# A change to a kernel

A Trainium2 kernel in raw Bass. Each change is traced through the code before it is run; then its result is given, and at the end why.

## The inputs

The reference program's inputs, by name, type and shape:

~~~text
x: float32 [8, 128, 128]
ctx_1024: float32 [8, 120, 128]
L0_attn_Wqkv: float32 [384, 128]
L0_attn_Wg: float32 [16, 128]
L0_attn_bg: float32 [16]
L0_attn_Wb: float32 [16, 128]
L0_attn_bb: float32 [16]
L0_attn_Wout: float32 [128, 128]
L0_xattn_Wq: float32 [128, 128]
L0_xattn_bq: float32 [128]
L0_xattn_Wk: float32 [128, 128]
L0_xattn_bk: float32 [128]
L0_xattn_Wv: float32 [128, 128]
L0_xattn_bv: float32 [128]
L0_xattn_Wo: float32 [128, 128]
L0_xattn_bo: float32 [128]
L0_ffn_W1: float32 [128, 512]
L0_ffn_b1: float32 [512]
L0_ffn_quantum_phases: float32 [512]
L0_ffn_quantum_weights_real: float32 [512]
L0_ffn_quantum_weights_imag: float32 [512]
L0_ffn_W2: float32 [512, 128]
L0_ffn_b2: float32 [128]
L1_attn_W_in: float32 [128, 512]
L1_attn_b_in: float32 [512]
L1_attn_W_x: float32 [256, 32]
L1_attn_b_x: float32 [32]
L1_attn_W_dt: float32 [256, 256]
L1_attn_b_dt: float32 [256]
L1_attn_W_out: float32 [256, 128]
L1_attn_b_out: float32 [128]
L1_attn_A_log: float32 [256, 16]
L1_attn_D_param: float32 [256]
L1_xattn_gamma_media: float32 [128]
L1_xattn_beta_media: float32 [128]
L1_xattn_gamma_lat: float32 [128]
L1_xattn_beta_lat: float32 [128]
L1_xattn_Wq: float32 [128, 1024]
L1_xattn_bq: float32 [1024]
L1_xattn_Wkv: float32 [128, 2048]
L1_xattn_bkv: float32 [2048]
L1_xattn_Wo: float32 [1024, 128]
L1_xattn_bo: float32 [128]
L1_ffn_W_r: float32 [128, 128]
L1_ffn_W_k: float32 [128, 128]
L1_ffn_W_v: float32 [128, 128]
L1_ffn_mu_r: float32 [128]
L1_ffn_mu_k: float32 [128]
~~~

## The kernel

This version passes the check below. Parts that the changes do not touch are left out, as marked.

~~~python
from contextlib import ExitStack
import numpy as np
import concourse.bass as bass
from concourse import mybir
F32 = mybir.dt.float32
BF16 = mybir.dt.bfloat16
ALU = mybir.AluOpType
ACT = mybir.ActivationFunctionType
AX = mybir.AxisListType
P = 128
B, T, D = 8, 128, 128
BT = B * T
HB = B // 2
# ... lines 14 to 17 left out
TC = 120
NM = TC // 16
NK = NM * 16
FF = 512
NF = FF // P
DI = 256
NH = DI // P
# ... lines 25 to 29 left out
PI_F = float(np.nextafter(np.float32(np.pi), np.float32(0)))
ROUND = 1.5 * 2.0 ** 23
# ... lines 32 to 57 left out
def columns(pack):
    at, out = 0, {}
# ... lines 60 to 63 left out
def decoder(nc, first, x, early, context, fold, late, rows, out):
    with ExitStack() as ctx:
        sems = {}
        def S(name):
            name = RIDES[name][0] if name in RIDES else name
            if name not in sems:
                sems[name] = ctx.enter_context(nc.semaphore(name))
            return sems[name]
# ... lines 72 to 81 left out
        def W(name):
            pack, at, w = where[name]
            return tiles[pack][:, at:at + w]
        row_in = sb("rows_in", [P, len(ROWS), D])
        pick = sb("pick_wide", [3 * 2 * NS, NS, P], BF16)
        ident = W("ident")
        xrow = sb("xrow", [P, 2, B, D])
        xres = sb("xres", [P, B, D])
        xcol = sb("xcol", [P, B, T])
# ... lines 91 to 96 left out
        fold_vo = sb("fold_vo", [P, XH, D])
# ... lines 98 to 117 left out
        def normed(n, k=B):
            if n in (4, 7):
                return 3 * B + k + (HB if n == 7 else 0) + (HB if k > HB else 0)
            if n == 5 and k > HB or n == 6 and k <= HB:
                return 5 * B + HB + k
            return {1: 0, 2: B, 3: 2 * B, 5: 5 * B, 6: 6 * B}[n] + k
# ... lines 124 to 132 left out
        def bank(k, n=1):
            return ps[:, k * BANK:(k + n) * BANK]
# ... lines 135 to 138 left out
        A = Arena()
# ... lines 140 to 142 left out
        A.at = 0
        sub_t = A(NC * 2 * DH * C)
        solved = A.at
        A.at = 0
        u_terms = A(2 * C * DH * (DH + 1)).rearrange("p (n i t j) -> p n i t j", n=2, t=C, i=DH)
        s_terms = A(2 * DH * DH * (C + 1)).rearrange("p (n i j t) -> p n i j t", n=2, i=DH, j=DH)
        A.at = max(A.at, solved)
# ... lines 150 to 153 left out
        A.at = end
# ... lines 155 to 169 left out
        NR = NC // 2
# ... lines 171 to 185 left out
        A = Arena()
# ... lines 187 to 193 left out
        A = Arena()
# ... lines 195 to 197 left out
        dtu = A(NH * BT).rearrange("p (n t) -> p n t", n=NH)
# ... lines 199 to 213 left out
        s3_ang = arena[:, hist_at:hist_at + NF * BT].rearrange("p (n t) -> p n t", n=NF)
        s3_t = c_wide.rearrange("p n t -> p (n t)").rearrange("p (n t) -> p n t", n=2)
# ... lines 216 to 279 left out
        def _(sp):
# ... lines 281 to 297 left out
            for b, end in PARTS:
                sp.wait_ge(S("normed"), normed(6, end))
                sp.dma_start(out[b:end].rearrange("b t c -> t b c"), xrow[:, 0, b:end]).then_inc(S("stored"), 16)
            sp.wait_ge(S("stored"), len(PARTS) * 16)
        @block.vector
        def _(ve):
# ... lines 304 to 309 left out
            def then(ins):
                step(ins)
                join()
            tt, stt, ts = nc.vector.tensor_tensor, nc.vector.scalar_tensor_tensor, nc.vector.tensor_scalar
            def landed(n, g, k):
                ve.wait_ge(S("projected"), (n - 1) * B + (g + 1) * HB)
                statistics(half(g), landing(g, k))
                ts(veps[:, g * HB:(g + 1) * HB], mv[:, g * HB:(g + 1) * HB, 1], EPS, None, ALU.add).then_inc(S("var"), 1)
# ... lines 318 to 325 left out
            def sbuf_rows(n):
                return {b: xrow[:, n % 2, b] for b in range(B)}
# ... lines 328 to 334 left out
            def norm_finish(n, part, batches, src, dst):
                ve.wait_ge(S("rstd"), halves(n, part))
                for b in batches:
                    ts(dst[:, b], src[b], mv[:, b, 0:1], rstd[:, b:b + 1],
                       ALU.subtract, ALU.mult).then_inc(S("normed"), 1)
                ve.wait_ge(S("normed"), normed(n, batches[-1] + 1))
# ... lines 341 to 353 left out
            ts(cveps[0:TC], cmv[0:TC, :, 1], EPS, None, ALU.add).then_inc(S("ctx_var"), 1)
            for n in range(2):
# ... lines 356 to 358 left out
                nc.vector.tensor_reduce(norm2[n], square[:, n * T * DH:(n + 1) * T * DH].rearrange("p (t j) -> p t j", j=DH),
                                        AX.X, ALU.add).then_inc(S("square_sum"), 1)
                ve.wait_ge(S("square_sum"), n + 1)
                ts(norm2[n], norm2[n], 1e-24, None, ALU.max).then_inc(S("floored"), 1)
            for n, dst in ((0, K), (1, Q)):
                h = slice(n * T, (n + 1) * T)
                if n:
                    ve.wait_ge(*after("ctx_root", 1))
                    then(nc.vector.reciprocal(crstd[0:TC], crstd[0:TC]))
                    stt(cmean_rstd[0:TC], cmv[0:TC, :, 0], -1.0, crstd[0:TC], ALU.mult, ALU.mult).then_inc(S("ctx_rstd"), 1)
# ... lines 369 to 383 left out
            at, rows_k = 0, []
            for t in range(1, C):
                n = NC * t * DH
                rows_k.append(gram_k[:, at:at + n].rearrange("p (c i j) -> p c i j", i=t, j=DH))
                at += n
# ... lines 389 to 391 left out
            for t in range(1, C):
                step(nc.vector.tensor_reduce(low[:, :, t, 0:t], rows_k[t - 1], AX.X, ALU.add))
# ... lines 394 to 413 left out
            rows_i = [slice(0, DH // 2), slice(DH // 2, DH)]
            HI = DH // 2
            for c in range(NC):
# ... lines 417 to 421 left out
                if c:
# ... lines 423 to 428 left out
                    for g, h in enumerate(rows_i):
                        half_join(g)
                        nc.vector.tensor_reduce(U[:, c, h], ut[:, h], AX.X, ALU.add).then_inc(S("u_ready"), 1)
                if c + 1 < NC:
# ... lines 433 to 438 left out
                    for g, h in enumerate(rows_i):
                        half_join(g)
                        nc.vector.tensor_reduce(state[:, c + 1, h], st[:, h], AX.X, ALU.add).then_inc(S("state_ready"), 1)
# ... lines 442 to 448 left out
            step(nc.vector.tensor_reduce(parts[:, 0], prod_s[:, :, c % NR].rearrange("p j t i -> p t i j"), AX.X, ALU.add))
            join()
            then(nc.vector.tensor_reduce(parts[:, 1], prod_a[:, :, c % NR].rearrange("p j t i -> p t i j"), AX.X, ALU.add))
            tt(osb.rearrange("p (i t) -> p t i", i=DH)[:, c * C:], parts[:, 0], parts[:, 1], ALU.add).then_inc(S("osb_last"), 1)
            def key_rows(n):
                ve.wait_ge(S("key0_mm"), n + 1)
                stt(key0[:, n * HB:(n + 1) * HB],
                    bank(n)[:, 0:HB * TC].rearrange("p (b t) -> p b t", b=HB)[:, :, 0:NK], W("bk0"),
                    W("mask_k").unsqueeze(1).to_broadcast([P, HB, NK]), ALU.add, ALU.mult).then_inc(S("key0"), 1)
# ... lines 458 to 463 left out
            def normal(n, g, k):
                norm_finish(n, g, half(g), landing(g, k), xrow[:, n % 2])
# ... lines 466 to 482 left out
            def shifted(g):
                h = slice(g * HB, (g + 1) * HB)
# ... lines 485 to 487 left out
                tt(s2e[:, h], sc.rearrange("p b (m h) -> p b m h", h=H), by_head(s2m, g),
                   ALU.subtract).then_inc(S("score0_shift"), 1)
            def probabilities(g):
                h = slice(g * HB, (g + 1) * HB)
                ve.wait_ge(S("exp0"), g + 1)
                then(nc.vector.tensor_reduce(s2d[:, h], s2e[:, h].rearrange("p b m h -> p b h m"), AX.X, ALU.add))
# ... lines 494 to 502 left out
            normal(2, 1, 3)
            def fraction(k):
                ve.wait_ge(S("angle"), 2 * (k + 1))
                if k >= 2:
                    ve.wait_ge(S("fraction"), k - 1)
                whole, turns = s3_t[:, k % 2], s3_ang[:, k]
                then(ts(whole, turns, ROUND, None, ALU.add))
                stt(turns, whole, ROUND, turns, ALU.subtract, ALU.subtract).then_inc(S("fraction"), 1)
            def gate3(k):
                ve.wait_ge(S("sine"), k + 1)
                for m in range(2):
                    f = 2 * (k % 2) + m
                    ang = s3_ang[:, k, m * 512:(m + 1) * 512]
                    stt(ang, ang, s3_cf[:, f:f + 1], bank(s3_banks[k] + m), ALU.mult, ALU.add).then_inc(S("gated"), 1)
            def rectified(k):
                for m in range(2):
# ... lines 519 to 531 stand in the diff
            ve.wait_ge(S("gated"), 2 * NF)
            rectified(2)
            rectified(3)
            def b_left(g):
                ve.wait_ge(S("xdbl"), g + 1)
                ve.wait_ge(S("bc_high"), g + 1)
                return tt(bc_r[32:64, cols(g)], bc_f[0:32, cols(g)], bc_parts[0:32, cols(g)], ALU.subtract)
            def b_low(g):
                tt(bc_parts[64:96, cols(g)], bc_r[32:64, cols(g)], bc_parts[32:64, cols(g)],
                   ALU.subtract).then_inc(S("bc_parts"), 1)
            h0 = cols(0)
            ve.wait_ge(S("dt_exp"), 1)
            then(ts(dtu[:, 0, h0], bank(4), 1.0, None, ALU.add))
            stt(dtu[:, 0, h0], dtu[:, 0, h0], 1.0, bank(4), ALU.subtract, ALU.subtract).then_inc(S("dt_lost"), 1)
            b_left(0).then_inc(S("bc_left"), 1)
            ve.wait_ge(S("bc_left"), 1)
            then(nc.vector.tensor_copy(bc_parts[32:64, h0], bc_r[32:64, h0]))
# ... lines 549 to 555 stand in the diff
            then(tt(dtu[:, 0, h0], dt[:, 0, h0], u4[:, 0, h0], ALU.mult))
            def drive_of(q):
                g, n, s = at_step(q)
                ve.wait_ge(S("b_mm"), q + 1)
                if s == 0 and q:
                    ve.wait_ge(S("dtu_ready"), q // NS)
                tt(chain(q), dtu[:, n, cols(g)], chain(q), ALU.mult).then_inc(S("drive"), 1)
            def scan_of(q):
                ve.wait_ge(S("fade"), q + 1)
                ve.wait_ge(S("drive"), q + 1)
                if q >= NBUF:
                    ve.wait_ge(S("read_out"), q - NBUF + 1)
                nc.vector.tensor_tensor_scan(hist[:, q % NBUF], fade[:, q % NFADE], chain(q), 0.0,
                                             ALU.mult, ALU.add).then_inc(S("scan"), 1)
            def gate_turned(m):
                ve.wait_ge(*after("y_back", m + 1))
                ve.wait_ge(S("gz"), m + 1)
                at = cols(m // 2)
                tt(yg[:, m % 2, at], y_back(m), gz[:, m % 2, at], ALU.mult).then_inc(S("y_gated"), 1)
            def variances(g):
                h = slice(g * HB, (g + 1) * HB)
                statistics(range(g * HB, (g + 1) * HB), sbuf_rows(0))
                ts(veps[:, h], mv[:, h, 1], EPS, None, ALU.add).then_inc(S("var"), 1)
            def normal4(g):
                norm_finish(4, g, range(g * HB, (g + 1) * HB), sbuf_rows(0), xrow[:, 0])
            def latents(g):
                ve.wait_ge(S("lat_rstd"), g + 1)
                for b in range(g * HB, (g + 1) * HB):
                    ts(kv_lat[:, b], xrow[:, 0, b], lat_rstd[:, b:b + 1], None, ALU.mult).then_inc(S("normed"), 1)
# ... lines 585 to 639 left out
            def add5(b):
# ... lines 641 to 643 left out
                tt(xrow[:, 1, b], out5_bank(b), xres[:, b], ALU.add).then_inc(S("y5_out"), 1)
            def stat5(b):
                ve.wait_ge(S("y5_out"), b + 1)
                then(nc.vector.bn_stats(stats[:, b], xrow[:, 1, b]))
                then(nc.vector.bn_aggr(mv[:, b], stats[:, b]))
                for first, last in PARTS:
                    if b == last - 1:
                        ts(veps[:, first:last], mv[:, first:last, 1], EPS, None, ALU.add).then_inc(S("var"), 1)
            def finish5(part):
                norm_finish(5, part, range(*PARTS[part]), sbuf_rows(1), xrow[:, 1])
            def gated_residual(part):
                first, last = PARTS[part]
                h = slice(first * T, last * T)
                ve.wait_ge(S("recept"), part + 1)
                ve.wait_ge(S("kv_mm"), last)
                then(stt(gate6[:, h], gate6[:, h], 1.0, bank(key6[part])[:, 0:(last - first) * T], ALU.add, ALU.mult))
                then(stt(xrow[:, 0, first:last], gate6[:, h].rearrange("p (b c) -> p b c", c=D), 0.5,
                         xrow[:, 1, first:last], ALU.mult, ALU.add))
            def variances6(part):
                first, last = PARTS[part]
                statistics(range(first, last), sbuf_rows(0))
                ts(veps[:, first:last], mv[:, first:last, 1], EPS, None, ALU.add).then_inc(S("var"), 1)
            def finish6(part):
                norm_finish(6, part, range(*PARTS[part]), sbuf_rows(0), xrow[:, 0])
# ... lines 668 to 704 left out
        def _(po):
# ... lines 706 to 711 left out
            def then(ins):
                step(ins)
                join()
            tt, ts = nc.gpsimd.tensor_tensor, nc.gpsimd.tensor_scalar
# ... lines 716 to 735 left out
            ts(bgcum, bgcum, -1.0, None, ALU.mult).then_inc(S("decayed"), 1)
# ... lines 737 to 744 left out
            at = 0
# ... lines 746 to 786 left out
            def residual(n, g, bias):
                h = slice(g * HB, (g + 1) * HB)
                po.wait_ge(S("normed"), normed(n - 1))
                tt(xres[:, h], xrow[:, (n - 1) % 2, h], bias.unsqueeze(1).to_broadcast([P, HB, D]),
                   ALU.add).then_inc(S("residual"), 1)
            def residual_half(n, g, bias):
                h = slice(g * HB, (g + 1) * HB)
                po.wait_ge(S("normed"), normed(n - 1, HB * (g + 1)))
                tt(xres[:, h], xrow[:, (n - 1) % 2, h], bias.unsqueeze(1).to_broadcast([P, HB, D]),
                   ALU.add).then_inc(S("residual"), 1)
# ... lines 797 to 806 left out
            ts(s3_th, s3_th, PI_F, -PI_F, ALU.min, ALU.max).then_inc(S("theta"), 1)
# ... lines 808 to 810 left out
            ts(s3_bias, s3_bias, 1 / TWO_PI, None, ALU.mult).then_inc(S("theta"), 1)
# ... lines 812 to 822 left out
            ts(s3_cf, s3_cf, 0.1, None, ALU.mult).then_inc(S("gate_factor"), 1)
# ... lines 824 to 830 left out
            for n in range(NH):
                ts(diag_d[:, n], ident, W("d_skip")[:, n:n + 1], None, ALU.mult).then_inc(S("diag_d"), 1)
# ... lines 833 to 839 left out
            def softplus(m, part):
# ... lines 841 to 853 left out
                if part == 4:
                    join()
                    po.wait_ge(S("dt_log"), m + 1)
                    tt(dt_of(m), dt_of(m), dt_l[:, m - 1], ALU.add).then_inc(S("dt"), 1)
# ... lines 858 to 868 left out
            def scaled_latents(g, part):
                h = slice(g * HB, (g + 1) * HB)
                if part == 0:
                    po.wait_ge(S("turned"), 3 * B + HB * (g + 1))
                    step(tt(kv_lat[:, h], kv_lat[:, h], row_in[:, ROWS.index("g_lat")].unsqueeze(1).to_broadcast([P, HB, D]), ALU.mult))
                else:
                    join()
                    tt(kv_lat[:, h], kv_lat[:, h], row_in[:, ROWS.index("be_lat")].unsqueeze(1).to_broadcast([P, HB, D]),
                       ALU.add).then_inc(S("kv_lat"), 1)
            for q in range(NQ - 1):
# ... lines 879 to 888 left out
                if q == NK4 + 9:
                    po.wait_ge(S("fold_bo_sum"), 1)
                    tt(fold_bo[:], fold_bo[:], row_in[:, ROWS.index("bo1")], ALU.add).then_inc(S("fold_bo"), 1)
                if q == NK4 + 5:
                    power(4, 0)
                    then(ts(mean_rstd[:, 0:HB], mv[:, 0:HB, 0], -1.0, None, ALU.mult))
# ... lines 895 to 911 left out
            ts(omm[:, 0:1], W("mu_k"), -1.0, 1.0, ALU.mult, ALU.add).then_inc(S("one_minus_mu"), 1)
            ts(omm[:, 1:2], W("mu_r"), -1.0, 1.0, ALU.mult, ALU.add).then_inc(S("one_minus_mu"), 1)
            po.wait_ge(S("one_minus_mu"), 2)
            for n, (w, mu) in enumerate((("w_k", "mu_k"), ("w_r", "mu_r"))):
                ts(w_now[:, n], W(w), W(mu), None, ALU.mult).then_inc(S("w_mixed"), 1)
                ts(w_prev[:, n], W(w), omm[:, n:n + 1], None, ALU.mult).then_inc(S("w_mixed"), 1)
# ... lines 918 to 924 left out
        def _(ac):
            act = nc.scalar.activation
            tables = [0]
            def table_of(function):
                if tables[0]:
                    ac.wait_ge(S("table"), tables[0])
                act(table[:], ident[:, 0:1], function, bias=float(function == ACT.Ln)).then_inc(S("table"), 1)
                tables[0] += 1
            def columns_out(n, g):
                ac.wait_ge(S("turned"), (n - 1) * B + HB * (g + 1))
                act(xcol[:, g * HB:(g + 1) * HB], turned_bank(n, g).rearrange("p (b t) -> p b t", b=HB),
                    ACT.Copy).then_inc(S("xcol"), 1)
            for b in range(0, B, 2):
                ac.wait_ge(S("qkv_mm"), b + 1)
                act(qkvt[:, :, b], bank(b)[:, 0:3 * D + 2 * H].rearrange("p (n h) -> p n h", h=H), ACT.Copy).then_inc(S("qkv_even"), 1)
# ... lines 940 to 953 left out
            act(k_ps, K, ACT.Copy).then_inc(S("k_ps"), 1)
            ac.wait_ge(S("w_start"), 1)
            ac.wait_ge(S("beta_v"), 1)
            act(w_ps[:, own], X[:, own, :, DH:], ACT.Copy).then_inc(S("w_ps"), 1)
            for g in range(2):
                ac.wait_ge(S("fold_qk_mm"), 4 * (g + 1))
                act(fold_qk[:, 4 * g:4 * g + 4], bank(6 + g).rearrange("p (h c) -> p h c", h=4), ACT.Copy).then_inc(S("fold_qk"), 1)
            ac.wait_ge(S("ctx_rstd"), 1)
            for b in range(B):
                act(kv_ctx[0:TC, b], kv_ctx[0:TC, b], ACT.Identity, bias=cmean_rstd[0:TC, b:b + 1],
                    scale=crstd[0:TC, b:b + 1]).then_inc(S("ctx_norm"), 1)
            ac.wait_ge(S("late_in"), 16)
            act(pick[:], W("pick")[0:96, 0:NS].unsqueeze(2).to_broadcast([96, NS, P]), ACT.Copy).then_inc(S("pick"), 1)
            ac.wait_ge(S("low_ready"), 1)
            ac.wait_ge(S("k_end"), 1)
            act(kend_ps, Kend.rearrange("p c t j -> p c j t"), ACT.Copy).then_inc(S("kend_ps"), 1)
            ac.wait_ge(S("cleared"), 4)
            at = 0
            for t in range(C):
                k, n = (6, at) if t < C - 1 else (7, 0)
                if t == C - 1:
                    ac.wait_ge(S("solved"), 1)
                    act(U[:, 0], v_ps[:, 0].rearrange("p t i -> p i t"), ACT.Copy).then_inc(S("u_first"), 1)
                    act(X[:, 1:NC - NP, :, 0:DH], v_ps[:, 1:NC - NP], ACT.Copy).then_inc(S("u_first"), 1)
                ac.wait_ge(S("att_mm"), 1 if t < C - 1 else 2)
                act(att[:, :, t, 0:t + 1], bank(k)[:, n:n + NC * (t + 1)].rearrange("p (c i) -> p c i", i=t + 1),
                    ACT.Copy).then_inc(S("att_raw"), 1)
                at += NC * (t + 1)
            def outputs_out(g):
                n = (NR - g) * C
                ac.wait_ge(S("o_mm"), NR * (g + 1) - g)
                act(osb.rearrange("p (i t) -> p i t", i=DH)[:, :, g * NR * C:g * NR * C + n],
                    bank(6 + g)[:, 0:n * DH].rearrange("p (t i) -> p i t", i=DH), ACT.Copy).then_inc(S("osb"), 1)
            for c in range(NC - 1):
# ... lines 988 to 991 left out
                if c == NC - NP - 1:
                    ac.wait_ge(S("solved_last"), 1)
                    act(w_ps[:, lent], X[:, lent, :, DH:], ACT.Copy).then_inc(S("w_ps"), 1)
                if c:
                    if c >= 3:
                        ac.wait_ge(S("u_ready"), 2 * (c - 2))
                    act(u_terms[:, c % 2, :, :, DH], X[:, c, :, 0:DH].rearrange("p t i -> p i t"), ACT.Copy).then_inc(S("u0_laid"), 1)
# ... lines 999 to 1001 left out
                act(s_terms[:, c % 2, :, :, C], state[:, c], ACT.Copy, scale=gcum[:, c, C - 1:C]).then_inc(S("s_laid"), 1)
            ac.wait_ge(S("u_ready"), 2 * (NC - 3))
            act(u_terms[:, (NC - 1) % 2, :, :, DH], X[:, NC - 1, :, 0:DH].rearrange("p t i -> p i t"), ACT.Copy).then_inc(S("u0_laid"), 1)
# ... lines 1005 to 1007 left out
            act(ot[:, 512:].rearrange("p (n i) -> p n i", i=DH),
                bank(6, 2).rearrange("p (i n) -> p n i", i=DH)[:, P // 2:], ACT.Copy).then_inc(S("o_rows_second"), 1)
            ac.wait_ge(S("o_cols_mm"), 2 * HB)
            act(otT[:, 512:], bank(5), ACT.Copy).then_inc(S("o_cols_second"), 1)
# ... lines 1012 to 1014 left out
            def exponentials0(g):
                e = s2_e[:, g * HB * NK:(g + 1) * HB * NK]
                ac.wait_ge(S("score0_shift"), g + 1)
                act(e, e, ACT.Exp, scale=float(DH) ** -0.5).then_inc(S("exp0"), 1)
            def turned0(g):
                ac.wait_ge(S("probT0_mm"), HB * (g + 1))
                act(s2_pT[0:NK, g * 512:(g + 1) * 512], bank(4 + g)[0:NK], ACT.Copy).then_inc(S("probT0"), 1)
# ... lines 1022 to 1024 left out
            columns_out(1, 0)
            queries0(0)
            columns_out(1, 1)
# ... lines 1028 to 1034 left out
            act(na, na, ACT.Copy, scale=-1.0).then_inc(S("neg_a"), 1)
# ... lines 1036 to 1038 left out
            act(s3_sin, s3_th, ACT.Sin).then_inc(S("theta_sin"), 1)
            turned0(1)
            mixed0(1)
            def angle(k, blocks=(0, 1)):
                for m in blocks:
                    f = 2 * (k % 2) + m
                    ac.wait_ge(S("hid_mm"), 2 * k + m + 1)
                    act(s3_ang[:, k, m * 512:(m + 1) * 512], bank(s3_banks[k] + m), ACT.Identity,
                        bias=s3_bias[:, f:f + 1], scale=0.1 / TWO_PI).then_inc(S("angle"), 1)
            def rectified(k):
                for m in range(2):
                    f = 2 * (k % 2) + m
                    ac.wait_ge(S("gated"), 2 * k + m + 1)
                    act(s3_act[0][:, f], s3_ang[:, k, m * 512:(m + 1) * 512], ACT.Relu,
                        bias=W("b1")[:, f:f + 1]).then_inc(S("act3"), 1)
            def sine(k):
                ac.wait_ge(S("fraction"), k + 1)
                act(s3_ang[:, k], s3_ang[:, k], ACT.Sin, scale=-2 * PI_F).then_inc(S("sine"), 1)
            columns_out(2, 0)
            angle(0)
            angle(1)
            columns_out(2, 1)
            sine(0)
            angle(2, (0,))
            sine(1)
            angle(2, (1,))
            rectified(0)
# ... lines 1066 to 1073 stand in the diff
            def gate_in(n, g, k):
                ac.wait_ge(S("z_mm"), NH * g + n + 1)
                act(gz[:, n, cols(g)], bank(k), ACT.Silu, bias=W("b_in")[:, NH + n:NH + n + 1]).then_inc(S("gz"), 1)
            def rows_b(g, k):
                ac.wait_ge(S("xdbl_mm"), g + 1)
                act(bc_f[0:32, cols(g)], bank(k)[0:32], ACT.Identity, bias=W("b_x")[0:32]).then_inc(S("xdbl"), 1)
                act(bc_parts[0:32, cols(g)], bank(k)[0:32], ACT.Identity, bias=W("b_x")[0:32]).then_inc(S("bc_high"), 1)
            def step_abs(m, k, dst):
                ac.wait_ge(S("dt_mm"), m + 1)
                act(dst, bank(k), ACT.Abs, bias=W("b_dt")[:, m % 2:m % 2 + 1]).then_inc(S("dt_abs"), 1)
            def step_relu(m, k, dst):
                ac.wait_ge(S("dt_mm"), m + 1)
                act(dst, bank(k), ACT.Relu, bias=W("b_dt")[:, m % 2:m % 2 + 1]).then_inc(S("dt_relu"), 1)
            def step_exp(m, dst):
                ac.wait_ge(S("dt_abs"), m + 1)
                act(dst, dst, ACT.Exp, scale=-1.0).then_inc(S("dt_exp"), 1)
            def step_log(m, dst, src):
                ac.wait_ge(S("dt_exp"), m + 1)
                act(dst, src, ACT.Ln, bias=1.0).then_inc(S("dt_log"), 1)
            def block_of(tile, m):
                return tile[:, m % 2, cols(m // 2)]
            def fading(q):
                g, n, s = at_step(q)
                if s == 0:
                    ac.wait_ge(S("dt"), q // NS + 1)
                if q >= NFADE:
                    ac.wait_ge(S("scan"), q - NFADE + 1)
                act(fade[:, q % NFADE].rearrange("p (b t) -> p b t", t=T)[:, :, 1:],
                    dt[:, n, cols(g)].rearrange("p (b t) -> p b t", t=T)[:, :, 1:], ACT.Exp,
                    scale=neg_a[:, n, s:s + 1]).then_inc(S("fade"), 1)
# ... lines 1104 to 1113 stand in the diff
            table_of(ACT.Exp)
            ac.wait_ge(S("fade_zero"), 1)
            ac.wait_ge(S("neg_a"), 2)
            fading(0)
            fading(1)
            fading(2)
            def latents_out(g):
                ac.wait_ge(S("turned"), 3 * B + HB * (g + 1))
                act(kvT[:, g * HB:(g + 1) * HB, TC:], bank(6 + g).rearrange("p (b t) -> p b t", b=HB), ACT.Identity,
                    bias=W("be_lat"), scale=W("g_lat")).then_inc(S("kvT_lat"), 1)
            def query_out(g, h):
                ac.wait_ge(S("q5_mm"), g * XH + h + 1)
                act(s5_q[g][h], query_bank(g, h), ACT.Identity,
                    bias=fold_bq[:, h:h + 1], scale=float(D) ** -0.5).then_inc(S("q5"), 1)
            def exponentials(u):
# ... lines 1129 to 1134 left out
            def turned_out(u):
# ... lines 1136 to 1138 left out
                act(s5_pT[:, u % 2], turned5_bank(u), ACT.Copy).then_inc(S("probT5"), 1)
            def mixed_out(u):
# ... lines 1141 to 1143 left out
                act(s5_z[:, u % 4], mixed5_bank(u), ACT.Copy).then_inc(S("z5"), 1)
            def y_out(m):
                ac.wait_ge(S("seen_used"), (m + 1) * NS)
                act(yg[:, m % 2, cols(m // 2)], y_bank(m), ACT.Copy).then_inc(S("y0_out"), 1)
            def scaled5(u):
                ac.wait_ge(*after("inverse5", u + 1))
                for h in range(2):
                    ins = act(s5_p[:, u % 2, h], s5_p[:, u % 2, h], ACT.Copy, scale=s5_rden[:, u % 2, h:h + 1])
# ... lines 1152 to 1155 left out
            for q in range(NQ):
                if q == 0:
                    step_abs(1, 6, block_of(dt_e, 1))
                    step_relu(1, 6, block_of(dt, 1))
                if q == 1:
                    step_exp(1, block_of(dt_e, 1))
                if q == 3:
                    for k in range(2):
                        ac.wait_ge(S("fold_vo_mm"), 4 * (k + 1))
                        act(fold_vo[:, 4 * k:4 * k + 4], bank(4 + k).rearrange("p (h c) -> p h c", h=4), ACT.Copy).then_inc(S("fold_vo"), 1)
                if q == 5:
                    columns_out(3, 1)
# ... lines 1168 to 1172 left out
                if q == 15:
                    step_abs(2, 6, block_of(dt_e, 2))
                    step_relu(2, 6, block_of(dt, 2))
# ... lines 1176 to 1179 left out
                if q == 19:
                    ac.wait_ge(S("bc_left"), 2)
                    act(bc_parts[32:64, cols(1)], bc_r[32:64, cols(1)], ACT.Copy).then_inc(S("bc_mid"), 1)
                if q == 20:
                    step_abs(3, 4, block_of(dt_e, 3))
                    step_relu(3, 4, block_of(dt, 3))
# ... lines 1186 to 1197 left out
                if q in (29, 30):
                    k = q - 29
                    ac.wait_ge(S("ctxT5_mm"), HB * (k + 1))
                    act(kvT[:, k * HB:(k + 1) * HB, 0:TC], bank(CTX_BANKS[k]).rearrange("p (b t) -> p b t", b=HB)[:, :, 0:TC],
                        ACT.Identity, bias=W("be_med"), scale=W("g_med")).then_inc(S("kvT_ctx"), 1)
                if q in (32, 33):
                    k = q - 32
                    ac.wait_ge(*after("ctx_back", HB * (k + 1)))
                    act(kv_ctx[0:TC, k * HB:(k + 1) * HB], bank(CTX_BANKS[k])[0:TC].rearrange("p (b c) -> p b c", b=HB),
                        ACT.Copy).then_inc(S("kv_ctx"), 1)
                if q == NK4 + 3:
                    ac.wait_ge(S("fold_bo_mm"), 1)
                    act(fold_bq[:], bank(7)[:, 0:XH], ACT.Copy, scale=float(D) ** -0.5).then_inc(S("fold_bq"), 1)
                    act(fold_bo[:], bank(7)[:, D:2 * D], ACT.Copy).then_inc(S("fold_bo_sum"), 1)
                if q == NK4 + 7:
                    ac.wait_ge(*after("mean_rstd", 1))
                    for b in range(HB):
                        act(xrow[:, 0, b], bank(4)[:, b * D:(b + 1) * D], ACT.Identity, bias=mean_rstd[:, b:b + 1],
                            scale=rstd[:, b:b + 1]).then_inc(S("normed"), 1)
                if q == NK4 + 9:
                    ac.wait_ge(S("lat_rstd"), 1)
                    ac.wait_ge(S("normed"), normed(4, HB))
                    for b in range(HB):
                        act(kv_lat[:, b], xrow[:, 0, b], ACT.Copy, scale=lat_rstd[:, b:b + 1]).then_inc(S("normed"), 1)
# ... lines 1222 to 1252 left out
            def columns6_out(part):
                first, last = PARTS[part]
                ac.wait_ge(S("turned"), 4 * B + last)
                act(xpad[:, first:last, 1:], bank(turned6[part])[:, 0:(last - first) * T].rearrange("p (b t) -> p b t", t=T),
                    ACT.Copy).then_inc(S("xpad"), 1)
# ... lines 1258 to 1264 left out
            def tanh6(part):
                first, last = PARTS[part]
                ac.wait_ge(S("r6_mm"), last)
                act(gate6[:, first * T:last * T], bank(turned6[part])[:, 0:(last - first) * T], ACT.Tanh,
                    scale=0.5).then_inc(S("recept"), 1)
# ... lines 1270 to 1295 left out
        def _(pe):
            mm, turn = nc.tensor.matmul, nc.tensor.transpose
            xT = W("xT").rearrange("p (b t) -> p b t", b=B)
            def stay_awake(n, k):
                for _ in range(n):
                    mm(bank(k)[:, 0:256], ident, W("w_qkvgb")[:, 0:256], start=True, stop=True)
            def turn_half(n, g):
                for b in range(g * HB, (g + 1) * HB):
                    pe.wait_ge(S("normed"), normed(n, b + 1))
                    turn(turned_bank(n, g)[:, b % HB * T:(b % HB + 1) * T], xrow[:, n % 2, b], ident).then_inc(S("turned"), 1)
            pe.wait_ge(S("first_in"), 16)
            for b in range(B):
                if b == HB:
                    pe.wait_ge(S("second_in"), 16)
                mm(bank(b)[:, 0:3 * D + 2 * H], xT[:, b], W("w_qkvgb"), start=True, stop=True).then_inc(S("qkv_mm"), 1)
            pe.wait_ge(S("qkv_even"), B // 2)
            pe.wait_ge(S("qkv_odd"), B // 2)
            for m in range(2):
                ins = turn(bank(4)[:, m * T:(m + 1) * T], qkvt[:, 3 * DH + m].rearrange("p b h -> p (b h)"), ident)
            ins.then_inc(S("gates_turned"), 1)
            for n, (k, sem) in ((0, (1, "kq_turned")), (1, (0, "kq_turned")), (3, (2, "v_turned"))):
                for j in range(DH):
                    ins = turn(bank(2 * n, 2)[:, j * T:(j + 1) * T],
                               qkvt[:, k * DH + j].rearrange("p b h -> p (b h)"), ident)
# ... lines 1320 to 1324 left out
            for h in range(XH):
                mm(bank(6, 2)[:, h * D:(h + 1) * D], fq[:, h], fk[:, h], start=True, stop=True).then_inc(S("fold_qk_mm"), 1)
# ... lines 1327 to 1330 left out
            for k, (at, end) in enumerate(((0, cells), (cells, cells + NC * C))):
                pe.wait_ge(S("gram_q"), C - 1 + k)
                for j in range(DH):
                    ins = mm(bank(6 + k)[:, 0:end - at], ident, gram_j[:, at:end, j], start=(j == 0), stop=(j == DH - 1))
                ins.then_inc(S("att_mm"), 1)
            pe.wait_ge(S("att_raw"), C)
            for c in range(0, NC - 1, 2):
                n_c = min(2, NC - 1 - c)
                at = c % NR * C * DH
                for n, pr in enumerate((prod_s, prod_a)):
                    pe.wait_ge(S("prods"), 2 * (c + n_c - 1) + n + 1)
                    for j in range(C):
                        ins = mm(bank(6 + c // NR)[:, at:at + n_c * C * DH], ident,
# ... lines 1344 to 1350 left out
            for g in range(2):
                mm(bank(g)[:, 0:HB * TC], W("wk0"), W("ctxT")[:, g * HB * TC:(g + 1) * HB * TC],
                   start=True, stop=True).then_inc(S("key0_mm"), 1)
            def residual_in(n, g, k):
# ... lines 1355 to 1358 left out
                mm(bank(k), ident, xres[:, g * HB:(g + 1) * HB], start=True, stop=False)
# ... lines 1360 to 1363 left out
            for i in range(DH):
                turn(bank(6, 2)[:, i * P:(i + 1) * P], osb[:, i * T:(i + 1) * T], ident).then_inc(S("o_rows_mm"), 1)
            def turn_outputs(g):
                for b in range(g * HB, (g + 1) * HB):
                    turn(bank(4, 2)[:, b * T:(b + 1) * T], ot[:, b * D:(b + 1) * D], ident).then_inc(S("o_cols_mm"), 1)
            def project1(g):
                for b in range(g * HB, (g + 1) * HB):
                    mm(bank(2, 2)[:, b * D:(b + 1) * D], otT[:, b * T:(b + 1) * T], W("w_out0"),
# ... lines 1372 to 1380 left out
            for g in range(2):
                for b in range(g * HB, (g + 1) * HB):
                    ins = mm(bank(6, 2)[0:NK, b * D:(b + 1) * D], cT[:, b, 0:NK], W("wv0"), start=True, stop=True)
                ins.then_inc(S("val0_mm"), 1)
            def query0(g):
                pe.wait_ge(S("xcol"), g + 1)
                mm(bank(g), W("wq0"), xcol[:, g * HB:(g + 1) * HB], start=True, stop=True).then_inc(S("q0_mm"), 1)
            def scores0(g):
                pe.wait_ge(S("q0"), g + 1)
                pe.wait_ge(S("val0"), g + 1)
                for b in range(g * HB, (g + 1) * HB):
                    mm(bank(2, 2)[:, b * T:b * T + NK], s2_q[:, b * T:(b + 1) * T], key0[:, b],
                       start=True, stop=True).then_inc(S("score0"), 1)
            def turn_probabilities0(g):
                pe.wait_ge(S("prob0"), g + 1)
                for b in range(g * HB, (g + 1) * HB):
                    turn(bank(4, 2)[0:NK, b * T:(b + 1) * T], s2_p[:, b * NK:(b + 1) * NK], ident).then_inc(S("probT0_mm"), 1)
            def mix0(g):
                pe.wait_ge(S("probT0"), g + 1)
                for b in range(g * HB, (g + 1) * HB):
                    mm(bank(0, 2)[:, b * T:(b + 1) * T], val0[0:NK, b], s2_pT[0:NK, b * T:(b + 1) * T],
                       start=True, stop=True).then_inc(S("o0_mm"), 1)
            def project2(g):
                pe.wait_ge(S("o0"), g + 1)
                for b in range(g * HB, (g + 1) * HB):
                    mm(bank(2, 2)[:, b * D:(b + 1) * D], s2_oT[:, b * T:(b + 1) * T], W("wo0"),
                       start=False, stop=b % HB == HB - 1).then_inc(S("projected"), 1)
            turn_half(1, 0)
# ... lines 1409 to 1411 left out
            turn_half(1, 1)
# ... lines 1413 to 1417 left out
            stay_awake(1, 6)
            mix0(0)
            stay_awake(1, 6)
# ... lines 1421 to 1424 left out
            stay_awake(1, 6)
            project2(1)
            w2 = W("w2").rearrange("p (f c) -> p f c", f=NF)
            def hidden(k, blocks=(0, 1)):
                g = k // 2
                pe.wait_ge(S("xcol"), 2 + g + 1)
                for m in blocks:
                    f = 2 * (k % 2) + m
                    mm(bank(s3_banks[k] + m), W("w1")[:, f * P:(f + 1) * P], xcol[:, g * HB:(g + 1) * HB],
                       start=True, stop=True).then_inc(S("hid_mm"), 1)
            def project3(g, k):
                for first in (0, 2):
                    pe.wait_ge(*((S("act3"), first + 2) if g == 0 else after("act3_second", first + 2)))
                    for b in range(g * HB, (g + 1) * HB):
                        for f in (first, first + 1):
                            ins = mm(bank(k)[:, b % HB * D:(b % HB + 1) * D], s3_act[g][:, f, b % HB * T:(b % HB + 1) * T], w2[:, f],
                                     start=False, stop=(f == NF - 1 and b == (g + 1) * HB - 1))
                        if first:
                            ins.then_inc(S("projected"), 1)
            turn_half(2, 0)
            hidden(0)
            hidden(1)
            turn_half(2, 1)
            hidden(2)
            hidden(3)
            pe.wait_ge(S("gated"), 1)
            residual_in(3, 0, 0)
            project3(0, 0)
            stay_awake(8, 1)
# ... lines 1454 to 1474 stand in the diff
            residual_in(3, 1, 7)
            project3(1, 7)
            def widen_b(q):
                g, n, s = at_step(q)
                if q == 2:
                    pe.wait_ge(S("dt"), 1)
                if q >= 3:
                    pe.wait_ge(S("scan"), q - 2)
                if q == NK4:
                    pe.wait_ge(S("bc_parts"), 2)
                mm(chain(q), pick[:, s], bc_parts[0:96, cols(g)], start=True, stop=True).then_inc(S("b_mm"), 1)
            def skip_term(n, g):
                for b in range(HB):
                    mm(y_bank(n)[:, b * T:(b + 1) * T], u4[:, n, (g * HB + b) * T:(g * HB + b + 1) * T], diag_d[:, n],
                       start=(b == 0), stop=False)
            def accumulate(p):
# ... lines 1491 to 1495 left out
                for b in range(HB):
                    ins = mm(y_bank(p // NS)[:, b * T:(b + 1) * T], seen[:, p % NBUF, b * T:(b + 1) * T], ident,
                             is_transpose=True, start=False, stop=last and b == HB - 1)
                ins.then_inc(S("seen_used"), 1)
            def turn_back(m):
                pe.wait_ge(S("y0_out"), m + 1)
                for b in range(HB):
                    at = (m // 2 * HB + b) * T
                    ins = turn(y_back(m)[:, b * T:(b + 1) * T], yg[:, m % 2, at:at + T], ident)
                ins.then_inc(S("y_back"), 1)
            wo = W("w_out").rearrange("p (n c) -> p n c", n=NH)
            fold_v, fold_o = fv, fo
            def output4(g, k, batches, landed=False):
                pe.wait_ge(S("y_gated"), NH * (g + 1))
                for b in batches:
                    for n in range(NH):
                        ins = mm(bank(k)[:, b * D:(b + 1) * D], yg[:, n, (g * HB + b) * T:(g * HB + b + 1) * T], wo[:, n],
                                 start=(n == 0 and not landed),
                                 stop=(n == NH - 1 and (not landed or b == batches[-1])))
                    ins.then_inc(S("projected"), 1)
            def turn_latents(g):
                for b in range(g * HB, (g + 1) * HB):
                    pe.wait_ge(S("normed"), normed(7, b + 1))
                    turn(bank(6, 2)[:, b * T:(b + 1) * T], kv_lat[:, b], ident).then_inc(S("turned"), 1)
            def query(g, h):
# ... lines 1521 to 1525 left out
                mm(query_bank(g, h), fold_qk[:, h], kvT[:, g * HB:(g + 1) * HB, TC:], start=True, stop=True).then_inc(S("q5_mm"), 1)
            def similar(u):
# ... lines 1528 to 1533 left out
                for i in range(2):
                    ins = mm(sim_bank(u)[:, i * 256:i * 256 + KV], s5_q[b // HB][h + i][:, b % HB * T:(b % HB + 1) * T], kvT[:, b],
                             start=True, stop=True)
                ins.then_inc(S("sim"), 1)
            def turn_probabilities(u):
# ... lines 1539 to 1545 left out
                for h in range(2):
                    turn(turned5_bank(u)[0:TC, h * T:(h + 1) * T], s5_p[:, u % 2, h, 0:TC], ident)
                    ins = turn(turned5_bank(u)[:, (2 + h) * T:(3 + h) * T], s5_p[:, u % 2, h, TC:], ident)
                ins.then_inc(S("probT5_mm"), 1)
            def mix_context(u):
# ... lines 1551 to 1557 left out
                mm(mixed5_bank(u), kv_ctx[0:TC, b], s5_pT[0:TC, u % 2, 0:2 * T], start=True, stop=False)
                mm(mixed5_bank(u), kv_lat[:, b], s5_pT[:, u % 2, 2 * T:], start=False, stop=True).then_inc(S("z5_mm"), 1)
            def output5(u):
# ... lines 1561 to 1567 left out
                for i in range(2):
                    ins = mm(out5_bank(b), s5_z[:, u % 4, i * T:(i + 1) * T], fold_vo[:, h + i],
                             start=(h + i == 0), stop=(h + i == XH - 1))
                ins.then_inc(S("y5_part"), 1)
            def turn6(part):
                first, last = PARTS[part]
                for b in range(first, last):
                    pe.wait_ge(S("normed"), normed(5, b + 1))
                    turn(bank(turned6[part])[:, (b - first) * T:(b - first + 1) * T], xrow[:, 1, b], ident).then_inc(S("turned"), 1)
            def mix6(part):
# ... lines 1578 to 1581 left out
                mm(k6, w_now[:, 0], xpad[:, first:last, 1:], start=True, stop=False)
                mm(k6, w_prev[:, 0], xpad[:, first:last, 0:T], start=False, stop=True).then_inc(S("k6_mm"), 1)
                for b in range(first, last):
                    r6 = bank(turned6[part])[:, (b - first) * D:(b - first + 1) * D]
                    mm(r6, xpad[:, b, 1:], w_now[:, 1], start=True, stop=False)
                    mm(r6, xpad[:, b, 0:T], w_prev[:, 1], start=False, stop=True).then_inc(S("r6_mm"), 1)
            def out6(part):
                first, last = PARTS[part]
                pe.wait_ge(S("k_act"), part + 1)
                for b in range(first, last):
                    mm(bank(key6[part])[:, (b - first) * D:(b - first + 1) * D], kact[:, b * T:(b + 1) * T], W("w_v"),
                       start=True, stop=True).then_inc(S("kv_mm"), 1)
            pe.wait_ge(S("bc_parts"), 1)
            pe.wait_ge(S("pick"), 1)
            pe.wait_ge(S("xdbl"), 1)
            widen_b(0)
            widen_b(1)
# ... lines 1599 to 1605 stand in the diff
                    widen_b(q + 2)
                if q >= 2:
                    p = q - 2
                    if p % NS == 0:
                        skip_term(p // NS % NH, p // NK4)
                    accumulate(p)
                if q in (1, 2):
                    for h in range(4 * (q - 1), 4 * q):
                        mm(bank(4, 2)[:, h * D:(h + 1) * D], fold_v[:, h], fold_o[:, h], start=True, stop=True).then_inc(S("fold_vo_mm"), 1)
                if q == 4:
                    pe.wait_ge(S("dt_relu"), 2)
                    turn_half(3, 1)
                if q == 6:
                    pe.wait_ge(S("xcol"), 6)
                    pe.wait_ge(S("fold_vo"), 2)
                if q in (6, 7):
                    project4(q - 6, 1, q - 2, "u_mm")
                if q == 12:
                    pe.wait_ge(S("u_in"), 2 * NH)
                    pe.wait_ge(S("dt_relu"), 2)
                if q in (12, 13):
                    ins = steps(2, 6, q - 12)
                    if q == 13:
                        ins.then_inc(S("dt_mm"), 1)
                if q in (14, 15):
                    ins = narrow(1, 7, q - 14)
                    if q == 15:
                        ins.then_inc(S("xdbl_mm"), 1)
                if q in (17, 18):
                    ins = steps(3, 4, q - 17)
                    if q == 18:
                        ins.then_inc(S("dt_mm"), 1)
                if q == 20:
                    pe.wait_ge(S("dt_relu"), 3)
                    project4(NH, 0, 6, "z_mm")
                if q == 21:
                    pe.wait_ge(S("bc_high"), 2)
                    project4(NH + 1, 0, 7, "z_mm")
                if q == 22:
                    pe.wait_ge(S("y0_out"), 1)
                    project4(NH, 1, 0, "z_mm")
                if q == 23:
                    pe.wait_ge(S("dt_relu"), 4)
                    project4(NH + 1, 1, 4, "z_mm")
# ... lines 1650 to 1652 left out
                if q in (28, 29):
                    k = q - 28
                    for i in range(HB):
                        turn(bank(CTX_BANKS[k])[:, i * T:i * T + TC], kv_ctx[0:TC, k * HB + i],
                             ident[0:TC, 0:TC]).then_inc(S("ctxT5_mm"), 1)
                if q in (31, 32):
                    k = q - 31
                    pe.wait_ge(S("kvT_ctx"), k + 1)
                    for i in range(HB):
                        turn(bank(CTX_BANKS[k])[0:TC, i * D:(i + 1) * D], kvT[:, k * HB + i, 0:TC],
                             ident).then_inc(S("ctx_back"), 1)
                if NK4 - 1 <= q < NK4 + 3:
                    for h in range(2 * (q - NK4 + 1), 2 * (q - NK4 + 2)):
                        mm(bank(7)[:, h:h + 1], fk[:, h], W("bq1")[:, h:h + 1], start=(h == 0), stop=False)
                        last = mm(bank(7)[:, D:2 * D], W("bv1")[:, h:h + 1].to_broadcast([P, P]), fo[:, h],
# ... lines 1668 to 1678 left out
                if NK4 + 5 <= q < NK4 + 10:
                    stay_awake(2, 6)
# ... lines 1681 to 1692 left out
                if q == NK4 + 22:
                    pe.wait_ge(S("y_gated"), NH + 1)
# ... lines 1695 to 1749 left out
def layout(i):
# ... lines 1751 to 1763 left out
    v = {
# ... lines 1765 to 1767 left out
        "ident": np.eye(P, dtype=np.float32),
# ... lines 1769 to 1779 left out
        "w_in": i["L1_attn_W_in"], "b_in": col(i["L1_attn_b_in"]), "w_x": blocks(i["L1_attn_W_x"]),
# ... lines 1781 to 1809 left out
~~~

## The check

Each version is built for the chip and then run in the instruction-level simulator with its race detector on. The run must end, and the outputs must be finite and agree with the reference within bounds. A version can fail by a data race, a semaphore race, a deadlock, NaN or inf, wrong values, a read of memory that it has not written, or a refusal by the build. The simulator fills memory that was never written with NaN and refuses most reads of bytes that still belong to an earlier tile. The race detector takes semaphore waits and drains, with what follows from them, as order. Queue order serves between TensorE's matmuls and transposes, except in the row-tile case below; on another engine it does not order a compute instruction's write after an earlier compute instruction's read, whatever the distance. It also counts as data races, when nothing orders them, two engines on one PSUM bank and 32-partition quadrant, reads included; two matmuls from different row tiles of one tiling mode into one bank and quadrant; and two Pool instructions in which different Q7 cores both read or both write the same 16 partitions, the cores being counted from each operand's start partition. A wait on an engine's compute instruction covers its earlier compute instructions. Most reads of SBUF or PSUM bytes last written under another tensor's name are refused, padding included.

## Change 1, to the kernel above

~~~diff
--- before.py
+++ after.py
@@ -519,13 +519,21 @@
                     f = 2 * (k % 2) + m
                     ts(s3_act[1][:, f], s3_ang[:, k, m * 512:(m + 1) * 512], W("b1")[:, f:f + 1], 0.0,
                        ALU.add, ALU.max).then_inc(S("act3_second"), 1)
+            def last_fraction(m):
+                ve.wait_ge(S("angle"), 7 + m)
+                ve.wait_ge(S("fraction"), 2 + m)
+                at = slice(m * 512, (m + 1) * 512)
+                whole, turns = s3_t[:, 1, at], s3_ang[:, 3, at]
+                then(ts(whole, turns, ROUND, None, ALU.add))
+                stt(turns, whole, ROUND, turns, ALU.subtract, ALU.subtract).then_inc(S("fraction"), 1)
             fraction(0)
             fraction(1)
             gate3(0)
             gate3(1)
             fraction(2)
+            last_fraction(0)
             landed(3, 0, 0)
-            fraction(3)
+            last_fraction(1)
             normal(3, 0, 0)
             gate3(2)
             gate3(3)
@@ -549,7 +557,7 @@
             b_low(0)
             ve.wait_ge(S("dt_lost"), 1)
             ve.wait_ge(S("dt_relu"), 1)
-            then(tt(dt[:, 0, h0], bank(3), dtu[:, 0, h0], ALU.subtract))
+            then(tt(dt[:, 0, h0], bank(0), dtu[:, 0, h0], ALU.subtract))
             ve.wait_ge(S("dt_log"), 1)
             tt(dt[:, 0, h0], bank(5), dt[:, 0, h0], ALU.add).then_inc(S("dt"), 1)
             ve.wait_ge(S("dt"), 1)
@@ -1066,8 +1074,14 @@
             rectified(1)
             angle(3)
             sine(2)
-            sine(3)
-            columns_out(3, 0)
+            for m in range(2):
+                ac.wait_ge(S("fraction"), 4 + m)
+                ins = act(s3_ang[:, 3, m * 512:(m + 1) * 512], s3_ang[:, 3, m * 512:(m + 1) * 512], ACT.Sin, scale=-2 * PI_F)
+            ins.then_inc(S("sine"), 1)
+            for m in range(2):
+                ac.wait_ge(S("turned"), 2 * B + 2 * (m + 1))
+                act(xcol[:, 2 * m:2 * m + 2], bank(4 - 3 * m)[:, 0:2 * T].rearrange("p (b t) -> p b t", b=2),
+                    ACT.Copy).then_inc(S("xcol"), 1)
             def inner(n, g, k):
                 ac.wait_ge(S("u_mm"), NH * g + n + 1)
                 act(u4[:, n, cols(g)], bank(k), ACT.Silu, bias=W("b_in")[:, n:n + 1]).then_inc(S("u_in"), 1)
@@ -1104,10 +1118,10 @@
             for n in range(NH):
                 inner(n, 0, 4 + n)
             table_of(ACT.Exp)
-            step_abs(0, 3, bank(4))
+            step_abs(0, 0, bank(4))
             step_exp(0, bank(4))
             rows_b(0, 2)
-            step_relu(0, 3, bank(3))
+            step_relu(0, 0, bank(0))
             table_of(ACT.Ln)
             ac.wait_ge(S("dt_lost"), 1)
             step_log(0, bank(5), bank(4))
@@ -1454,21 +1468,28 @@
             def project4(n, g, k, sem):
                 mm(bank(k), W("w_in")[:, n * P:(n + 1) * P], xcol[:, g * HB:(g + 1) * HB],
                    start=True, stop=True).then_inc(S(sem), 1)
-            turn_half(3, 0)
-            pe.wait_ge(S("xcol"), 5)
-            for n in range(NH):
-                project4(n, 0, 4 + n, "u_mm")
+            for b in range(HB):
+                pe.wait_ge(S("normed"), normed(3, b + 1))
+                turn(bank(4 - b // 2 * 3)[:, b % 2 * T:(b % 2 + 1) * T], xrow[:, 1, b], ident).then_inc(S("turned"), 1)
+            for m in range(2):
+                pe.wait_ge(S("xcol"), 5 + m)
+                for n in range(NH):
+                    ins = mm(bank(4 + n)[:, 2 * m * T:2 * (m + 1) * T], W("w_in")[:, n * P:(n + 1) * P], xcol[:, 2 * m:2 * m + 2],
+                             start=True, stop=True)
+                    if m:
+                        ins.then_inc(S("u_mm"), 1)
             wx = W("w_x").rearrange("p (n s) -> p n s", n=NH)
             wdt = W("w_dt").rearrange("p (n d) -> p n d", n=NH)
             def narrow(g, k, n):
                 return mm(bank(k)[0:32], wx[:, n], u4[:, n, cols(g)], start=(n == 0), stop=(n == NH - 1))
             def steps(m, k, n):
                 return mm(bank(k), wdt[:, n, m % 2 * P:(m % 2 + 1) * P], u4[:, n, cols(m // 2)], start=(n == 0), stop=(n == NH - 1))
-            pe.wait_ge(S("gated"), 2 * NF)
+            pe.wait_ge(S("gated"), 6)
             for n in range(NH):
                 pe.wait_ge(S("u_in"), n + 1)
-                ins = steps(0, 3, n)
+                ins = steps(0, 0, n)
             ins.then_inc(S("dt_mm"), 1)
+            pe.wait_ge(S("gated"), 2 * NF)
             for n in range(NH):
                 ins = narrow(0, 2, n)
             ins.then_inc(S("xdbl_mm"), 1)
@@ -1599,7 +1620,7 @@
             for n in range(NH):
                 ins = steps(1, 6, n)
             ins.then_inc(S("dt_mm"), 1)
-            stay_awake(4, 0)
+            stay_awake(4, 3)
             pe.wait_ge(S("diag_d"), NH)
             for q in range(NQ):
                 if q + 2 < NQ:
~~~

### Trace

1. Hunks in order.
 - DVE: adds `last_fraction(m)`. It uses `angle` 7+m, `fraction` 2+m and halves of `s3_t[:, 1]` and `s3_ang[:, 3]`, and replaces `fraction(3)`. `fraction` now ends at 5.
 - DVE: the `dt` subtraction reads bank 0 instead of bank 3.
 - ACT: `sine(3)` becomes two halves with one `sine` increment. `columns_out(3, 0)` becomes two copies from banks 4 and 1, each incrementing `xcol`.
 - ACT: `step_abs(0, ..)` and `step_relu(0, ..)` use bank 0.
 - PE: `turn_half(3, 0)` becomes turns into banks 4 and 1. `u_mm` is done in halves after `xcol` 5 and 6. `steps(0, 0, n)` goes to bank 0 after `gated` 6, and the `gated` 8 wait moves before `narrow`.
 - PE: `stay_awake(4, 3)` replaces `stay_awake(4, 0)`.

2. Are the `fraction` counts right? `fraction(0..2)` give 1, 2, 3. `last_fraction(0)` gives 4 and `last_fraction(1)` gives 5. The scratch `s3_t[:, 1]` was last used by `fraction(1)`, value 2. The new waits are `fraction` 2 and 3, and both cover it. `angle` reaches 7 and 8 from `angle(3)`, matching `7 + m`. ACT waits `4 + m`, that is 4 and 5. Each half is 512 of 1024 columns. These counts agree.

3. `sine`: `gate3(3)` waits `sine` 4. The sole increment sits on the second half, and a wait on it covers the first half on the same engine. Correct.

4. Can these block? `last_fraction(0)` needs `angle(3)` on ACT, which follows `rectified(1)` and needs `gated` 4, already supplied by `gate3(1)`. It also needs `hid_mm` from `hidden(3)`, which PE issues before `residual_in(3, 0, 0)`. ACT waits `fraction` 5 after DVE's `landed(3, 0, 0)`, which needs `project3(0, 0)` and so `act3` 4, already issued on ACT ahead of that wait. No cycle appears.

5. Turns into banks 4 and 1: `bank(4 - b // 2 * 3)` gives 4, 4, 1, 1. ACT reads `bank(4 - 3 * m)`, 4 then 1, at `turned` 18 and 20. `s3_banks` is defined in omitted lines, but bank 1 was already written by `stay_awake(8, 1)`. The turns also wait for `normed(3, b + 1)`, and those increments come after `gate3(0)` and `gate3(1)` on DVE. Old code wrote banks 4 and 5 with nothing stronger than the full `normed` chain, which still precedes `gate3(2)`, so banks 4 and 5 cannot belong to k = 2 or 3. The old gate reads of banks 4 and 1 are therefore covered.

6. Halved `u_mm`: the m = 0 matmuls write banks 4 and 5 columns 0:256 after `xcol` 5, when the ACT copy of bank 4 is complete. ACT then reads bank 1 while PE writes 4 and 5, so there is no shared bank. The m = 1 matmul with `start=True` clears the written bits of the bank but not its data, as the Trainium skill's PSUM page states, so the finished first half survives. `u_mm` is incremented for m = 1 only, counts 1 and 2, as `inner` expects.

7. Bank 0 for `steps(0, 0, n)`: its earlier contents are the landing read by `landed(3, 0, 0)` and `normal(3, 0, 0)`. PE has waited for all four `normed` values and for `u_in`, so those reads are complete. `step_relu(0, 0, bank(0))` writes after the `step_abs` read, and `step_exp` between them waits `dt_abs` 1. The next writer of bank 0 seems to be `skip_term` at q = 2 (the q == 22 lines suggest y bank 0 there). `widen_b(2)` at q = 0 waits `dt` 1, which follows the DVE read of bank 0. Closed by that wait.

8. `stay_awake(4, 3)`: the gate reads of every bank are covered by `gated` 8, still waited before `narrow`, and bank 3 no longer holds the step values. Harmless.

9. `xcol` totals. Before: `columns_out` ran for (1,0), (1,1), (2,0), (2,1), (3,0), (3,1), giving 1 to 6. `hidden` waits 3 and 4, still right. Now the halves of (3,0) give 5 and 6, and `columns_out(3, 1)` at ACT loop q == 5 gives 7. Who waits for that last one? PE has `if q == 6: pe.wait_ge(S("xcol"), 6)`, which no hunk alters. It previously meant that `columns_out(3, 1)` was done. Now it is met by the second half of group 0, before the loop starts.

10. What does PE read next? `project4(q - 6, 1, q - 2, "u_mm")` at q = 6 and 7 reads `xcol[:, 4:8]`, which `columns_out(3, 1)` writes on ACT. Does something else order them?
 - `fold_vo` 2 comes from ACT at q == 3, ahead of the q == 5 copy, so it does not cover it.
 - `widen_b(8)` at PE q = 6 waits `scan` 6, that is `scan_of(5)`, which needs `fade` 6. The loop's own `fading` calls are in omitted lines. With `fading(0..2)` issued beforehand, a lead of three would put `fading(5)` at ACT q = 2, before the copy.
 - `accumulate(4)` concerns step 4, and its waits are not shown.
 - PE's own `turn_half(3, 1)` at q == 4 precedes the copy, not the reverse.
 No printed line orders the ACT write before the PE read.

11. The consequence is a write on ACT and a read on PE of the same SBUF bytes, unordered. The bytes still hold layer 2 columns, written under the same name, so there is no unwritten read. A stale read would give finite wrong values, but the race detector would report the access first.

12. Weighing: the sine halves, bank moves and `fraction` counts all close. The unmoved `xcol` 6 wait stands out as the failure, an unordered RAW on `xcol[:, HB:]`. The remaining doubt is whether the unseen `fading` placement supplies order by accident. The forecast is a data race.

Verdict before the run: it fails with a data race (chance of passing: 5 in 100).

### Result

The version failed with a data race.

~~~text
RaceCondition: Single-core race (core 0)
READ(xcol) without proper synchronization with prior op WRITE(xcol) which is Activation instruction #133, but this READ is only synchronized with Activation instructions through #130.
Prior Instruction I-2425 : ACT Activation wait:S[turned]>=24 out=[dt.float32@xcol_set+512:[[1024, 128], [1, 512]]] in=[dt.float32@ps_set+3072:[[4096, 128], [1, 512]], 0, 1, 0] func=ActivationFunctionType.Copy  update:S[xcol]++1
Current Instruction I-3496 :  PE Matmult wait:S[fold_vo]>=2 out=[dt.float32@ps_set+2048:[[4096, 128], [1, 512]]] in=[dt.float32@xcol_set+512:[[1024, 128], [1, 512]], dt.float32@late_in_set+1040:[[2847, 128], [1, 128]]] start_tensor_calc=True stop_tensor_calc=True tile_size=(128, 128) tile_position=(0, 0)  update:S[u_mm]++1
~~~

## Trying a fix

Step 9 found this fault. The write is `columns_out(3, 1)`, ACT #133, behind `S[turned]>=24`; the read is `project4(0, 1, 4, "u_mm")` at q == 6, ordered only through ACT #130. The group 1 copy is now `xcol` increment 7, so that wait needs 7.

~~~diff
--- before.py
+++ after.py
@@ -1638,5 +1638,5 @@
                     turn_half(3, 1)
                 if q == 6:
-                    pe.wait_ge(S("xcol"), 6)
+                    pe.wait_ge(S("xcol"), 7)
                     pe.wait_ge(S("fold_vo"), 2)
                 if q in (6, 7):
~~~

The seventh `xcol` increment sits on the group 1 copy at ACT q == 5, so a wait for 7 orders both `project4` reads after it. No cycle arises: that copy needs `turned` 24, which PE supplies at q == 4, the same dependency as before the change. The other printed `xcol` waits, 1 to 6, fit their copies. The remaining risk is a later fault that this race hid, or an `xcol` wait in a left-out line; both look small. Chance of passing: 94 in 100.

The patched version passed the check.

The run confirms that the wait for 7 closes the race and that nothing later in the check fails; the patched version was not run on a chip. The patch cures the fault. It restores the order that the old 6 gave and keeps every hunk of the change. The forecast guessed that no left-out line holds another `xcol` wait that needs raising, and the pass agrees. No other printed place needs mending.

## Why change 1 failed

The deciding rule comes from the check's statement: a read on one engine must be ordered after the write on another by waits or drains, directly or by what follows from them. A count names a write only through the increments issued before it, and splitting `columns_out(3, 0)` moved every later number up by one.

Before the change, `pe.wait_ge(S("xcol"), 6)` at q == 6 stood for the last copy and protected the read of `xcol[:, 4:8]`. The Trainium skill's architecture page says engines run in parallel and synchronize only through semaphores, so a chip could read the old layer's columns too (not run).

The trace in hindsight. The forecast was right. Steps 9 and 10 decided it and hold: the unchanged wait for 6, then the read of `xcol[:, 4:8]`. Step 10's placement of `fading(5)` at ACT q = 2 was a guess over left-out lines, and steps 5 and 7 leaned on `s3_banks` and a y bank that are not printed. The failing run settled step 12's doubt: no accidental order reaches the copy. The patched version passed, so no second fault stood behind the race.

To carry over. When one producer call is split into several that each increment a counting semaphore, recount every later wait on that semaphore, including those in code the diff leaves alone, and check which write each threshold now stands for.
